# A change to a kernel

A Trainium2 kernel in raw Bass. Each change is traced through the code before it is run; then its result is given, and at the end why.

## The inputs

The reference program's inputs, by name, type and shape:

~~~text
x: float32 [5120, 64]
adj: float32 [5120, 5120]
L0_gnn_W_u: float32 [64, 64]
L0_gnn_diag_u: float32 [2048]
L0_gnn_par_u: float32 [2]
L0_gnn_W_i: float32 [64, 64]
L0_gnn_diag_i: float32 [3072]
L0_gnn_par_i: float32 [2]
L0_gnn_ln_gamma: float32 [64]
L0_gnn_ln_beta: float32 [64]
L1_gnn_W1: float32 [64, 64]
L1_gnn_wih1: float32 [192, 64]
L1_gnn_whh1: float32 [192, 64]
L1_gnn_bih1: float32 [192]
L1_gnn_bhh1: float32 [192]
L1_gnn_W2: float32 [64, 64]
L1_gnn_wih2: float32 [192, 64]
L1_gnn_whh2: float32 [192, 64]
L1_gnn_bih2: float32 [192]
L1_gnn_bhh2: float32 [192]
~~~

## The kernel

This version passes the check below. Parts that the changes do not touch are left out, as marked.

~~~python
from contextlib import ExitStack
import concourse.bass as bass
from concourse import mybir
F32 = mybir.dt.float32
ALU = mybir.AluOpType
ACT = mybir.ActivationFunctionType
AX = mybir.AxisListType
P = 128
D = 64
N = 5120
G = N // P
CACHED = 4
BLK = 512
GB = BLK // P
NR = N // BLK
NK = (N - CACHED * P) // BLK
LN_EPS = 1e-5
USER_GROUPS = 16
# ... lines 19 to 52 stand in the diff
        for step in order:
            if step[:2] in per:
                n += per[step[:2]]
# ... lines 56 to 77 stand in the diff
    def up(self, instruction, by=1):
        self.n += by
        instruction.then_inc(self.sem, by)
        return self.n
def bass_two_layer_gnn(nc, x, adj, W_u, diag_u, par_u, W_i, diag_i, par_i, gamma, beta,
                       W1, wih1, whh1, bih1, bhh1, W2, wih2, whh2, bih2, bhh2, out):
    steps, chunks = plan_sweeps()
    POOL_X = 3 * PAIRS
    with ExitStack() as ctx:
        def sb(name, shape):
            return ctx.enter_context(nc.sbuf_tensor(name, shape, F32))
        def sem(name):
            return ctx.enter_context(nc.semaphore(name))
        at = sb("at", [P, CACHED, N])
        arena = sb("arena", [P, 14336])
        xs = sb("xs", [P, G, D])
        es = sb("es", [P, G, D])
        y1 = sb("y1", [P, G, D])
        hs = sb("hs", [P, N])
        work = sb("work", [P, 5, BLK])
        outs = sb("outs", [P, 2, GB * D])
        ident = sb("ident", [P, P])
        twice = sb("twice", [P, D])
        w_ui = sb("w_ui", [D, 2, D])
        w_rz = sb("w_rz", [P, 2, P])
        w_n = sb("w_n", [P, 2, P])
        w_12 = sb("w_12", [P, 2, D])
        gam = sb("gam", [P, D])
        bet = sb("bet", [P, D])
        b_ih = sb("b_ih", [P, 2, 2])
        b_hh = sb("b_hh", [P, 2, 2])
        b_rz = sb("b_rz", [P, 2])
        par = sb("par", [P, 2, 2])
        parp = sb("parp", [P, 2])
        dT = sb("dT", [G, P])
# ... lines 113 to 121 stand in the diff
        h0T = y1[:, 0:32, :].rearrange("p (s g) d -> p s (g d)", s=2)
        hT = es[:].rearrange("p g d -> p (g d)")
        y2 = es
        scratch = [hs[:, :].rearrange("p (s f) -> p s f", s=10),
                   arena[:, NSTAGE * 2048:NSTAGE * 2048 + 5120].rearrange("p (s f) -> p s f", s=10)]
        ps = ctx.enter_context(nc.psum_tensor("ps", [P, 8, BLK], F32))
        Z_BANK, TP_BANK = 5, 6
        s_x = sem("x_loaded")
        s_w = sem("weights_loaded")
        s_idg = sem("identity_on_pool")
        s_id = sem("identity_ready")
        s_dve = sem("dve_steps")
        s_dve2 = sem("dve_mid_steps")
        s_act = sem("act_steps")
        s_act2 = sem("act_mid_steps")
# ... lines 137 to 147 stand in the diff
        s_p2 = sem("block_product_done")
        s_stage = [sem(f"chunk_loaded_{i}") for i in range(NSTAGE)]
        s_turn = sem("chunk_transposed")
        s_used = sem("chunk_used")
# ... lines 152 to 160 left out
        s_r = sem("rows_done")
        s_y = sem("rows_kept")
# ... lines 163 to 165 left out
        s_out = [sem(f"stored_{i}") for i in range(2)]
        weight_loads = [
            (dT[0:USER_GROUPS, :], diag_u.rearrange("(g p) -> g p", p=P)),
            (dT[USER_GROUPS:G, :], diag_i.rearrange("(g p) -> g p", p=P)),
            (par[:, 0, :], par_u.partition_broadcast(P)),
# ... lines 171 to 188 stand in the diff
            return ap.rearrange("p (h g d) -> p h g d", h=2, g=4)
        def spread(col):
            return col.rearrange("p (h g o) -> p h g o", h=2, o=1).broadcast_to([P, 2, 4, D])
        def spread3(col):
            return col.rearrange("p (g o) -> p g o", o=1).broadcast_to([P, 8, D])
# ... lines 194 to 201 left out
        def quarters(ap):
            return ap.rearrange("p (q j b) -> p q j b", q=4, b=32)
        last_of = {s[2 if s[0] == "chunk" else 1]: s for s in steps if s[0] in ("chunk", "cached")}
        block = ctx.enter_context(nc.Block())
# ... lines 206 to 221 stand in the diff
                    sp.wait_ge(s_turn, n - NSTAGE + 1)
                rows = adj[R * BLK:(R + 1) * BLK, :].rearrange("(i a) c -> a i c", a=32)
                for q in range(4):
                    sp.dma_start(incoming[32 * q:32 * q + 32, slot].rearrange("p (i c) -> p i c", c=P),
# ... lines 226 to 236 stand in the diff
                pool.wait_ge(s_act, setup_at["act", "norm", "c", c])
                xv = pair(xs, c)
                n = done.up(nc.gpsimd.tensor_tensor(xv, xv, eight(scratch[0][:, 5 + c, :]), ALU.add))
                pool.wait_ge(s_pool, n)
                for h in range(2):
                    v = xs[:, 20 * h + 4 * c:20 * h + 4 * c + 4, :]
                    done.up(nc.gpsimd.tensor_tensor(
# ... lines 244 to 251 stand in the diff
                    nc.scalar.activation(sc[:, 5 + c, :], sc[:, c, :], ACT.Square).then_inc(s_a, 1)
                elif stage == "b":
                    nc.scalar.activation(stat[:, c, 2, :], stat[:, c, 1, :], ACT.Sqrt, bias=eps[:], scale=1.0 / D
                                         ).then_inc(s_a, 1)
                else:
                    nc.scalar.activation(sc[:, 5 + c, :], sc[:, c, :], ACT.Relu).then_inc(s_a, 1)
            for kind, stage, c in SETUP:
                if kind == "norm":
                    norm_step(stage, c, setup_at["dve", "norm", stage, c], s_dve, s_act, scratch[0])
                elif kind == "keep":
                    act.wait_ge(s_pe, setup_at["pe", "turn", "", c])
                    if c >= 2:
# ... lines 264 to 294 stand in the diff
                    for h in range(2):
                        nc.scalar.activation(hs[D:P, (h * 20 + 4 * c) * P:(h * 20 + 4 * c + 4) * P],
                                             ps[D:P, 4 + h, :], ACT.Copy).then_inc(s_act2, 1)
# ... lines 298 to 316 stand in the diff
                    act.wait_ge(s_hv, t + 1)
                    if t < NR:
                        nc.scalar.activation(hs[D:P, cols], work[D:P, 2, :], ACT.Relu)
                        nc.scalar.activation(in_group_order(R, work[D:P, 0, :]), quarters(work[D:P, 2, :]), ACT.Relu
                                             ).then_inc(s_h, 1)
                    else:
# ... lines 323 to 338 stand in the diff
                    if R > 1:
                        act.wait_ge(s_m2k, R - 1)
                    nc.scalar.activation(work[0:D, 4, :], ps[D:P, 2 + R % 2, :], ACT.Copy).then_inc(s_m2t, 1)
            for i in range(2):
                act.wait_ge(s_out[i], 16 * (NR // 2))
        @block.vector
# ... lines 345 to 367 stand in the diff
                if stg == "a":
                    n = cnt.up(nc.vector.tensor_reduce(st[:, 0, :], src, AX.X, ALU.add))
                    dve.wait_ge(cnt.sem, n)
                    n = cnt.up(nc.vector.tensor_scalar(st[:, 0, :], st[:, 0, :], -1.0 / D, None, ALU.mult))
                    dve.wait_ge(cnt.sem, n)
                    if len(src.shape) == 4:
                        cnt.up(nc.vector.tensor_tensor(eight(sc[:, c, :]), src, spread(st[:, 0, :]), ALU.add))
                    else:
                        cnt.up(nc.vector.tensor_tensor(sc[:, c, :].rearrange("p (g d) -> p g d", d=D), src,
                                                       spread3(st[:, 0, :]), ALU.add))
                elif stg == "b":
                    dve.wait_ge(s_a, a_done)
                    cnt.up(nc.vector.tensor_reduce(st[:, 1, :], sc[:, 5 + c, :].rearrange("p (g d) -> p g d", d=D),
                                                   AX.X, ALU.add))
                else:
                    dve.wait_ge(s_a, a_done)
                    n = cnt.up(nc.vector.reciprocal(st[:, 3, :], st[:, 2, :]))
                    dve.wait_ge(cnt.sem, n)
                    v = sc[:, c, :].rearrange("p (g d) -> p g d", d=D)
                    cnt.up(nc.vector.tensor_tensor(v, v, spread3(st[:, 3, :]), ALU.mult))
            dve.wait_ge(s_x, 16)
            for kind, stage, c in SETUP:
                if kind == "norm":
# ... lines 391 to 396 stand in the diff
                        g0 = 20 * h + 4 * c
                        last = nc.vector.tensor_tensor(
                            es[:, g0:g0 + 4, :],
                            ps[:, 4, h * 4 * D:(h + 1) * 4 * D].rearrange("p (g d) -> p g d", d=D),
                            coef[:, g0:g0 + 4].rearrange("p (g o) -> p g o", o=1).broadcast_to([P, 4, D]), ALU.mult)
                    n = own.up(last)
                    dve.wait_ge(s_dve, n)
# ... lines 404 to 441 stand in the diff
                    if kind == "norm1" and stage == "c":
                        dve.wait_ge(s_dve2, mid.n)
                        v = sc[:, c, :].rearrange("p (g d) -> p g d", d=D)
                        n = mid.up(nc.vector.tensor_tensor(v, v, rows_of(gam[:]), ALU.mult))
                        dve.wait_ge(s_dve2, n)
                        dve.wait_ge(s_pool, POOL_X)
                        mid.up(nc.vector.tensor_tensor(pair(xs, c), eight(sc[:, c, :]), pair(xs, c), ALU.add))
                elif kind == "keep_y":
                    dve.wait_ge(s_pe2, mid_at["pe", "y", "", c])
                    mid.up(nc.vector.tensor_copy(pair(y1, c), eight(ps[:, 3, :])))
            assert mid.n == mid_at["dve"]
            def turn_chunk(n):
                slot, to = n % NSTAGE, n % NTURN
                dve.wait_ge(s_stage[slot], 64 * (n // NSTAGE + 1))
# ... lines 456 to 461 left out
            dve.wait_ge(s_pe2, mid_at["pe", "turn", "", PAIRS - 1])
            turn_chunk(0)
            turn_chunk(1)
            for step in steps:
# ... lines 466 to 481 stand in the diff
                                                            op0=ALU.add, op1=ALU.mult))
# ... lines 483 to 490 stand in the diff
                    nc.vector.tensor_tensor(work[D:P, 2, :], work[D:P, 2, :], work[D:P, 3, :], ALU.add
# ... lines 492 to 502 stand in the diff
                    R = step[1]
                    dve.wait_ge(s_m2t, R)
                    nc.vector.tensor_tensor(hs[0:D, R * BLK:(R + 1) * BLK], ps[0:D, 2 + R % 2, :], work[0:D, 4, :],
                                            ALU.add).then_inc(s_m2k, 1)
# ... lines 507 to 522 stand in the diff
                    if c >= 2:
                        pe.wait_ge(s_act, setup_at["act", "keep", "", c - 2])
                    for i in range(8):
# ... lines 526 to 615 stand in the diff
                    if c >= 1:
# ... lines 617 to 622 stand in the diff
                    last.then_inc(s_pe2, 1)
                elif kind == "y":
                    pe.wait_ge(s_act2, mid_at["act", "keep", "", c])
                    if c >= 1:
                        pe.wait_ge(s_dve2, mid_at["dve", "keep_y", "", c - 1])
                    for i in range(8):
                        last = mm(ps[:, 3, i * D:(i + 1) * D], work[D:P, 2 * (c % 2) + i // 4, (i % 4) * P:(i % 4 + 1) * P], w_12[D:P, 0, :],
                                  start=True, stop=True)
                    last.then_inc(s_pe2, 1)
            for step in steps:
                if step[0] in ("chunk", "cached"):
                    if step[0] == "chunk":
                        _, n, t, R, k, start = step
# ... lines 636 to 646 stand in the diff
                    second = t < NR and k < R and step[0] == "chunk"
                    if second:
                        pe.wait_ge(s_y, k + 1)
# ... lines 650 to 658 left out
                    if ends:
                        last.then_inc(s_m1, 1)
                    if second:
                        for j in range(GB):
                            h = j % 2
                            last = mm(ps[D * h:D * h + D, 2 + R % 2, :], y2[:, GB * k + j, :],
                                      turned[:, n % NTURN, j, :], start=k == 0 and j < 2,
                                      stop=k == R - 1 and j >= 2, skip_group_check=True)
                    if step[0] == "chunk":
# ... lines 668 to 674 stand in the diff
                    mm(ps[:, 4, :], w_rz[:, l, :], hs[:, R * BLK:(R + 1) * BLK], start=True, stop=True)
                    mm(ps[:, 5, :], w_n[:, l, :], hs[:, R * BLK:(R + 1) * BLK], start=True, stop=True
# ... lines 677 to 683 stand in the diff
                    for j in range(GB):
                        if t < NR:
                            last = mm(ps[:, 6, j * D:(j + 1) * D], work[D:P, 0, j * P:(j + 1) * P], w_12[D:P, 1, :],
                                      start=True, stop=True)
                        else:
                            last = mm(ps[:, 6, j * D:(j + 1) * D], hs[D:P, R * BLK + j * P:R * BLK + (j + 1) * P],
                                      ident[D:P, D:P], start=True, stop=True)
                    last.then_inc(s_r, 1)
# ... lines 692 to 695 left out
def kernel(**inputs):
# ... lines 697 to 702 left out
    for name in _INS:
        a = _np.ascontiguousarray(inputs[name])
        arrays[f"in_{name}_dram"] = a
        args.append(nc.dram_tensor(f"in_{name}_dram", a.shape, _mybir.dt.from_np(a.dtype), kind="ExternalInput").ap())
    for i, (shape, dtype) in enumerate(_OUTS):
        dt = _mybir.dt.from_np(_np.dtype(dtype))
        args.append(nc.dram_tensor(f"out_{i}_dram", shape, dt, kind="ExternalOutput").ap())
# ... lines 710 to 712 left out
~~~

## The check

Each version is built for the chip and then run in the instruction-level simulator with its race detector on. The run must end, and the outputs must be finite and agree with the reference within bounds. A version can fail by a data race, a semaphore race, a deadlock, NaN or inf, wrong values, a read of memory that it has not written, or a refusal by the build. The simulator fills memory that was never written with NaN and refuses most reads of bytes that still belong to an earlier tile. The race detector takes semaphore waits and drains, with what follows from them, as order. Queue order serves between TensorE's matmuls and transposes, except in the row-tile case below; on another engine it does not order a compute instruction's write after an earlier compute instruction's read, whatever the distance. It also counts as data races, when nothing orders them, two engines on one PSUM bank and 32-partition quadrant, reads included; two matmuls from different row tiles of one tiling mode into one bank and quadrant; and two Pool instructions in which different Q7 cores both read or both write the same 16 partitions, the cores being counted from each operand's start partition. A wait on an engine's compute instruction covers its earlier compute instructions. Most reads of SBUF or PSUM bytes last written under another tensor's name are refused, padding included.

## Change 1, to the kernel above

~~~diff
--- before.py
+++ after.py
@@ -19,34 +19,46 @@
 PAIRS = 5
 NSTAGE = 4
 NTURN = 3
+SB = 2 * P
+NSB = N // SB
+PG = 8
+NP = G // PG
+SWEEP3 = [0, 9, 1, 8, 2, 7, 3, 6, 4, 5]
+def block_of(t):
+    return t if t < NR else SWEEP3[t - NR]
 def plan_sweeps():
-    steps, chunks = [], []
+    steps, chunks, late = [], [], []
+    done = 0
     for t in range(2 * NR):
-        R = t % NR
-        if t < NR:
-            ks = [k for k in range(NK) if k != R - 1]
-            items = ks + ["cached"] + ([R - 1] if R > 0 else [])
+        R = block_of(t)
+        if t == 0:
+            items = [0, 5, 1, 6, 2, 7, 3, 8, 4, "cached"]
+        elif t < NR:
+            items = [k for k in range(NK) if k != R - 1] + ["cached", R - 1]
         else:
             items = list(range(R, NK)) + ["cached"]
-        gates_at = 0
-        rows_at = max(0, min(4, len(items) - 2))
+        if t >= 2:
+            while any(step == ("sum", t - 2) for _, _, step in late):
+                steps.append(late.pop(0)[2])
         for i, item in enumerate(items):
             if item == "cached":
                 steps.append(("cached", t, R))
             else:
                 steps.append(("chunk", len(chunks), t, R, item, i == 0))
                 chunks.append((R, item))
-            if t > 0 and i == gates_at:
-                steps.append(("gates", t - 1))
-            if t > 0 and i == rows_at:
-                steps.append(("rows", t - 1))
-                if 1 < t <= NR:
-                    steps.append(("second", t - 1))
-    steps += [("gates", 2 * NR - 1), ("rows", 2 * NR - 1)]
+            done += 1
+            while late and late[0][0] <= done:
+                steps.append(late.pop(0)[2])
+        for name, lag in (("sum", 1), ("gates", 2), ("state", 3), ("rows", 5)):
+            late.append((done + lag, t, (name, t)))
+        if 0 < t < NR:
+            late.append((done + 5, t, ("second", t)))
+    steps += [step for _, _, step in late]
     return steps, chunks
+ONCE = ("diag", "coef", "weights", "keep_weights")
 def skewed(stages, counts):
     order = [(kind, stage, i - lag) for i in range(PAIRS + max(s[2] for s in stages))
-             for kind, stage, lag in stages if 0 <= i - lag < PAIRS]
+             for kind, stage, lag in stages if 0 <= i - lag < PAIRS and (kind not in ONCE or i == lag)]
     at = {}
     for engine, (start, per) in counts.items():
         n = start
@@ -56,22 +68,22 @@
                 at[(engine,) + step] = n
         at[engine] = n
     return order, at
-DVE_SETUP = 7
-PE_SETUP = 2
+DVE_SETUP = 2
 SETUP, setup_at = skewed(
-    [("norm", "a", 0), ("norm", "b", 1), ("norm", "c", 2), ("turn", "", 2), ("keep", "", 2), ("prod", "", 3),
-     ("e", "", 3)],
-    {"dve": (DVE_SETUP, {("norm", "a"): 3, ("norm", "b"): 1, ("norm", "c"): 2, ("e", ""): 2}),
+    [("norm", "a", 0), ("norm", "b", 1), ("norm", "c", 2), ("turn", "", 2), ("keep", "", 2), ("diag", "", 2),
+     ("prod", "", 3),
+     ("coef", "", 3), ("e", "", 3)],
+    {"dve": (DVE_SETUP, {("norm", "a"): 3, ("norm", "b"): 1, ("norm", "c"): 2, ("coef", ""): 2, ("e", ""): 2}),
      "act": (0, {("norm", "a"): 1, ("norm", "b"): 1, ("norm", "c"): 1, ("keep", ""): 1}),
-     "pe": (PE_SETUP, {("turn", ""): 1, ("prod", ""): 1})})
+     "pe": (0, {("diag", ""): 1, ("turn", ""): 1, ("prod", ""): 1})})
 MIDDLE, mid_at = skewed(
-    [("hrows", "", 0), ("norm1", "a", 0), ("norm1", "b", 1), ("norm1", "c", 2), ("norm2", "a", 3), ("norm2", "b", 4),
+    [("hrows", "", 0), ("weights", "", 1), ("keep_weights", "", 1), ("norm1", "a", 0), ("norm1", "b", 1), ("norm1", "c", 2), ("norm2", "a", 3), ("norm2", "b", 4),
      ("norm2", "c", 5), ("turn", "", 5), ("keep", "", 5), ("y", "", 6), ("keep_y", "", 6)],
-    {"dve": (0, {("norm1", "a"): 3, ("norm1", "b"): 1, ("norm1", "c"): 4, ("norm2", "a"): 3, ("norm2", "b"): 1,
+    {"dve": (0, {("keep_weights", ""): 1, ("norm1", "b"): 1, ("norm1", "c"): 4, ("norm2", "a"): 3, ("norm2", "b"): 1,
                  ("norm2", "c"): 2, ("keep_y", ""): 1}),
      "act": (PAIRS, {("norm1", "a"): 1, ("norm1", "b"): 1, ("norm2", "a"): 1, ("norm2", "b"): 1,
                      ("norm2", "c"): 1, ("keep", ""): 4}),
-     "pe": (0, {("hrows", ""): 1, ("turn", ""): 1, ("y", ""): 1})})
+     "pe": (0, {("hrows", ""): 1, ("weights", ""): 1, ("turn", ""): 1, ("y", ""): 1})})
 class Count:
     def __init__(self, sem):
         self.sem, self.n = sem, 0
@@ -113,9 +125,10 @@
         coef = sb("coef", [P, G])
         eps = sb("eps", [P, 1])
         stat = sb("stat", [P, PAIRS, 4, 8])
-        zT = sb("zT", [P, P])
-        zs = sb("zs", [P, 2, D])
-        nat = arena[:, 0:2 * G * P].rearrange("p (s g c) -> p s g c", s=2, g=G)
+        zT = sb("zT", [P, SB])
+        zs = sb("zs", [P, 2, 2, D])
+        centre = sb("centre", [P, P])
+        piece = arena[:, 0:G * SB].rearrange("p (s g c) -> p s g c", s=NP, g=PG)
         incoming = arena[:, 0:NSTAGE * 2048].rearrange("p (s f) -> p s f", s=NSTAGE)
         turned = arena[:, NSTAGE * 2048:(NSTAGE + NTURN) * 2048].rearrange("p (s j i) -> p s j i", s=NTURN, j=GB)
         raw = y1[:, 32:40, :].rearrange("p (w h) d -> p w h d", w=4)
@@ -137,11 +150,12 @@
         s_pe = sem("pe_setup_steps")
         s_pe2 = sem("pe_mid_steps")
         s_pool = sem("pool_steps")
-        s_nat = [sem(f"block_loaded_{i}") for i in range(2)]
+        s_dw = sem("gru_weights_loaded")
+        s_piece = [sem(f"piece_loaded_{i}") for i in range(NP)]
+        s_pu = sem("pieces_used")
         s_tp = sem("transposes_done")
         s_ta = sem("transposes_kept_by_act")
         s_tv = sem("transposes_kept_by_dve")
-        s_zT = sem("z_transposed_done")
         s_zc = sem("z_transposed_copied")
         s_zn = sem("z_rows_done")
         s_z = sem("z_ready")
@@ -171,18 +185,19 @@
             (par[:, 1, :], par_i.partition_broadcast(P)),
             (w_ui[:, 0, :], W_u), (w_ui[:, 1, :], W_i),
             (gam[:], gamma.partition_broadcast(P)), (bet[:], beta.partition_broadcast(P)),
-            (w_12[D:P, 0, :], W1), (w_12[D:P, 1, :], W2),
         ]
+        gru_loads = [(w_12[D:P, 0, :], W1), (w_12[D:P, 1, :], W2)]
         for w, m in enumerate((wih1, whh1, wih2, whh2)):
-            weight_loads += [(raw[:, w, 0, :], m[0:P, :]), (raw[0:D, w, 1, :], m[P:3 * D, :])]
+            gru_loads += [(raw[:, w, 0, :], m[0:P, :]), (raw[0:D, w, 1, :], m[P:3 * D, :])]
         for l, (bi, bh) in enumerate(((bih1, bhh1), (bih2, bhh2))):
-            weight_loads += [
+            gru_loads += [
                 (b_ih[:, l, 0:1], bi[0:P].rearrange("(p o) -> p o", o=1)),
                 (b_hh[:, l, 0:1], bh[0:P].rearrange("(p o) -> p o", o=1)),
                 (b_ih[D:P, l, 1:2], bi[P:3 * D].rearrange("(p o) -> p o", o=1)),
                 (b_hh[0:D, l, 1:2], bh[P:3 * D].rearrange("(p o) -> p o", o=1)),
             ]
         WEIGHTS_IN = 16 * len(weight_loads)
+        GRU_IN = 16 * len(gru_loads)
         def pair(buf, c):
             return buf[:].rearrange("p (h g) d -> p h g d", h=2)[:, :, 4 * c:4 * c + 4, :]
         def eight(ap):
@@ -206,16 +221,15 @@
         @block.sync
         def _(sp):
             sp.dma_start(xs[:], x.rearrange("(g p) d -> p g d", p=P)).then_inc(s_x, 16)
-            def load_block(col, slot):
-                sp.dma_start(nat[:, slot], adj[:, bass.ds(col, P)].rearrange("(g p) c -> p g c", p=P)
-                             ).then_inc(s_nat[slot], 16)
-            load_block(0, 0)
-            load_block(P, 1)
-            with sp.Fori(1, G // 2) as pr:
-                for i in range(2):
-                    sp.wait_ge(s_zT, pr * 2 + (i - 1))
-                    load_block(pr * (2 * P) + i * P, i)
-            sp.wait_ge(s_zT, G)
+            for i in range(NP):
+                sp.dma_start(piece[:, i], adj[PG * P * i:PG * P * (i + 1), 0:SB].rearrange(
+                    "(g p) c -> p g c", p=P)).then_inc(s_piece[i], 16)
+            with sp.Fori(1, NSB) as b:
+                for i in range(NP):
+                    sp.wait_ge(s_pu, b * NP + (i + 1 - NP))
+                    sp.dma_start(piece[:, i], adj[PG * P * i:PG * P * (i + 1), bass.ds(b * SB, SB)].rearrange(
+                        "(g p) c -> p g c", p=P)).then_inc(s_piece[i], 16)
+            sp.wait_ge(s_pu, NP * NSB)
             for n, (R, k) in enumerate(chunks):
                 slot = n % NSTAGE
                 if n >= NSTAGE:
@@ -226,11 +240,19 @@
                                  rows[:, :, k * BLK + q * P:k * BLK + (q + 1) * P]).then_inc(s_stage[slot], 16)
         @block.gpsimd
         def _(pool):
+            for dst, src in weight_loads:
+                pool.dma_start(dst, src).then_inc(s_w, 16)
             own = Count(s_idg)
             n = own.up(nc.gpsimd.memset(ident[:], 0.0))
             pool.wait_ge(s_idg, n)
-            nc.gpsimd.affine_select(out=ident[:], in_=ident[:], compare_op=ALU.not_equal, fill=1.0, base=0,
-                                    pattern=[[-1, P]], channel_multiplier=1).then_inc(s_id, 1)
+            n = own.up(nc.gpsimd.affine_select(out=ident[:], in_=ident[:], compare_op=ALU.not_equal, fill=1.0, base=0,
+                                               pattern=[[-1, P]], channel_multiplier=1))
+            nc.gpsimd.memset(centre[:], 0.0)
+            nc.gpsimd.memset(centre[0:D, 0:D], -1.0 / D)
+            n = own.up(nc.gpsimd.memset(centre[D:P, D:P], -1.0 / D))
+            pool.wait_ge(s_idg, n)
+            nc.gpsimd.tensor_tensor(twice[:], ident[:, 0:D], ident[:, D:P], ALU.add)
+            nc.gpsimd.tensor_tensor(centre[:], centre[:], ident[:], ALU.add).then_inc(s_id, 1)
             pool.wait_ge(s_w, WEIGHTS_IN)
             done = Count(s_pool)
             for c in range(PAIRS):
@@ -244,8 +266,6 @@
                         v, v, bet[:].rearrange("p (g d) -> p g d", g=1).broadcast_to([P, 4, D]), ALU.add))
         @block.scalar
         def _(act):
-            for dst, src in weight_loads:
-                act.dma_start(dst, src).then_inc(s_w, 16)
             def norm_step(stage, c, centred, s_d, s_a, sc):
                 act.wait_ge(s_d, centred)
                 if stage == "a":
@@ -264,31 +284,36 @@
                         act.wait_ge(s_pe, setup_at["pe", "prod", "", c - 2])
                     nc.scalar.activation(h0T[0:D, c % 2, :].rearrange("p (b f) -> p b f", b=2),
                                          ps[0:D, 2 * (c % 2):2 * (c % 2) + 2, :], ACT.Copy).then_inc(s_act, 1)
+            for dst, src in gru_loads:
+                act.dma_start(dst, src).then_inc(s_dw, 16)
             def keep_z(b, half):
                 act.wait_ge(s_zn, b + 1)
-                nc.scalar.activation(zs[:, half, :], ps[:, TP_BANK + 1, 0:D], ACT.Copy).then_inc(s_z, 1)
+                nc.scalar.activation(zs[:, half].rearrange("p j d -> p (j d)"), ps[:, TP_BANK + 1, 0:2 * D], ACT.Copy).then_inc(s_z, 1)
             def keep_transposes(b, slot, first, z_of=None):
-                for s in range(0, 10, 2):
-                    act.wait_ge(s_tp, b * 10 + (s + 1))
+                for s in range(10):
+                    act.wait_ge(s_tp, b * 20 + (2 * s + 1))
                     if s == 0 and not first:
                         act.wait_ge(s_p2, b - 1)
-                    nc.scalar.activation(at[:, slot, s * BLK:(s + 1) * BLK], ps[:, TP_BANK, :], ACT.Copy
+                    nc.scalar.activation(at[:, 2 * slot, s * BLK:(s + 1) * BLK], ps[:, TP_BANK, :], ACT.Copy
                                          ).then_inc(s_ta, 1)
                     if s == 0 and z_of:
                         keep_z(*z_of)
             keep_transposes(0, 0, True)
             keep_transposes(1, 1, True, (0, 0))
-            with act.Fori(2, G - CACHED, 2) as b:
+            with act.Fori(2, NSB, 2) as b:
                 for i in range(2):
                     keep_transposes(b + i, i, False, (b + (i - 1), 1 - i))
-            for b in range(G - CACHED, G):
-                keep_transposes(b, b - (G - CACHED), False, (b - 1, (b - 1) % 2))
-            keep_z(G - 1, (G - 1) % 2)
-            act.wait_ge(s_p2, G)
+            keep_z(NSB - 1, (NSB - 1) % 2)
             for c in range(PAIRS):
+                act.wait_ge(s_p2, NSB + c)
                 nc.scalar.activation(hT[:, c * BLK:(c + 1) * BLK], ps[:, c, :], ACT.Copy).then_inc(s_act2, 1)
             for kind, stage, c in MIDDLE:
-                if kind == "norm2" or (kind == "norm1" and stage != "c"):
+                if kind == "norm1" and stage == "a":
+                    act.wait_ge(s_pe2, mid_at["pe", "hrows", "", c])
+                    nc.scalar.activation(scratch[1][:, 5 + c, :].rearrange("p (h g d) -> p g h d", h=2, d=D),
+                                         ps[:, 6 + c % 2, :].rearrange("p (g h d) -> p g h d", h=2, d=D), ACT.Square
+                                         ).then_inc(s_act2, 1)
+                elif kind == "norm2" or (kind == "norm1" and stage == "b"):
                     norm_step(stage, c, mid_at["dve", kind, stage, c], s_dve2, s_act2, scratch[1])
                 elif kind == "keep":
                     act.wait_ge(s_pe2, mid_at["pe", "turn", "", c])
@@ -298,19 +323,23 @@
                         nc.scalar.activation(in_group_order(c + 5 * h, work[D:P, 2 * (c % 2) + h, :]),
                                              quarters(ps[D:P, 4 + h, :]), ACT.Copy).then_inc(s_act2, 1)
             for step in steps:
-                if step[0] == "gates":
-                    t = step[1]
-                    l, R = t // NR, t % NR
-                    cols = slice(R * BLK, (R + 1) * BLK)
+                if step[0] == "sum":
+                    t = step[1]
                     act.wait_ge(s_m1, t + 1)
                     if t > 0:
                         act.wait_ge(s_m, t)
                     nc.scalar.activation(work[0:D, 0, :], ps[D:P, t % 2, :], ACT.Copy).then_inc(s_mt, 1)
+                elif step[0] == "gates":
+                    t = step[1]
                     act.wait_ge(s_g, t + 1)
                     if t > 0:
                         act.wait_ge(s_hv, t)
-                    nc.scalar.activation(work[:, 1, :], ps[:, 4, :], ACT.Sigmoid, bias=b_rz[:, l:l + 1]
+                    nc.scalar.activation(work[:, 1, :], ps[:, 4, :], ACT.Sigmoid, bias=b_rz[:, t // NR:t // NR + 1]
                                          ).then_inc(s_rz, 1)
+                elif step[0] == "state":
+                    t = step[1]
+                    l, R = t // NR, block_of(t)
+                    cols = slice(R * BLK, (R + 1) * BLK)
                     act.wait_ge(s_u, t + 1)
                     nc.scalar.activation(work[D:P, 3, :], work[D:P, 2, :], ACT.Tanh, bias=b_ih[D:P, l, 1:2]
                                          ).then_inc(s_n, 1)
@@ -323,16 +352,16 @@
                         nc.scalar.activation(hs[D:P, cols], work[D:P, 2, :], ACT.Relu).then_inc(s_h, 1)
                 elif step[0] == "rows":
                     t = step[1]
-                    R = t % NR
-                    act.wait_ge(s_r, t + 1)
+                    R = block_of(t)
                     if t < NR:
+                        act.wait_ge(s_r, t + 1)
                         nc.scalar.activation(y2[:, GB * R:GB * R + GB, :].rearrange("p g d -> p (g d)"),
                                              ps[:, 6, 0:GB * D], ACT.Copy).then_inc(s_y, 1)
                     else:
                         act.wait_ge(s_y, t + 1)
                         act.dma_start(out[R * BLK:(R + 1) * BLK, :].rearrange("(g p) d -> p g d", p=P),
-                                      outs[:, R % 2, :].rearrange("p (g d) -> p g d", d=D)
-                                      ).then_inc(s_out[R % 2], 16)
+                                      outs[:, t % 2, :].rearrange("p (g d) -> p g d", d=D)
+                                      ).then_inc(s_out[t % 2], 16)
                 elif step[0] == "second":
                     R = step[1]
                     act.wait_ge(s_used, last_of[R][1] + 1)
@@ -345,23 +374,7 @@
         def _(dve):
             own = Count(s_dve)
             own.up(nc.vector.memset(eps[:], LN_EPS))
-            n = own.up(nc.vector.memset(w_n[:], 0.0))
-            dve.wait_ge(s_w, WEIGHTS_IN)
-            own.up(nc.vector.tensor_tensor(parp[:], par[:, :, 0], par[:, :, 1], ALU.mult))
-            own.up(nc.vector.tensor_tensor(b_rz[:], b_ih[:, :, 0], b_hh[:, :, 0], ALU.add))
-            dve.wait_ge(s_id, 1)
-            n = own.up(nc.vector.tensor_tensor(twice[:], ident[:, 0:D], ident[:, D:P], ALU.add))
-            dve.wait_ge(s_pe, 2)
-            dve.wait_ge(s_dve, n)
-            last = None
-            for (g0, g1, w) in ((0, USER_GROUPS, 0), (USER_GROUPS, G, 1)):
-                last = nc.vector.tensor_scalar(coef[:, g0:g1], ps[:, 7, g0:g1], parp[:, w:w + 1], None, ALU.mult)
-            own.up(last)
-            for l in range(2):
-                nc.vector.tensor_copy(w_rz[:, l, :], ps[:, 4 + l, 0:P])
-                nc.vector.tensor_copy(w_n[0:D, l, D:P], ps[0:D, 4 + l, P + D:2 * P])
-                last = nc.vector.tensor_copy(w_n[D:P, l, 0:D], ps[D:P, 4 + l, P:P + D])
-            own.up(last)
+            own.up(nc.vector.memset(w_n[:], 0.0))
             assert own.n == DVE_SETUP
             def norm_step(cnt, stg, c, src, s_a, a_done, sc):
                 st = stat[:, c]
@@ -391,6 +404,16 @@
                     before = {"a": None, "b": "a", "c": "b"}[stage]
                     norm_step(own, stage, c, pair(xs, c), s_act,
                               before and setup_at["act", "norm", before, c], scratch[0])
+                elif kind == "coef":
+                    dve.wait_ge(s_w, WEIGHTS_IN)
+                    n = own.up(nc.vector.tensor_tensor(parp[:], par[:, :, 0], par[:, :, 1], ALU.mult))
+                    dve.wait_ge(s_dve, n)
+                    dve.wait_ge(s_pe, setup_at["pe", "diag", "", 0])
+                    nc.vector.tensor_scalar(coef[:, 0:USER_GROUPS], ps[:, 7, 0:USER_GROUPS], parp[:, 0:1], None,
+                                            ALU.mult)
+                    n = own.up(nc.vector.tensor_scalar(coef[:, USER_GROUPS:G], ps[:, 7, USER_GROUPS:G], parp[:, 1:2],
+                                                       None, ALU.mult))
+                    dve.wait_ge(s_dve, n)
                 elif kind == "e":
                     dve.wait_ge(s_pe, setup_at["pe", "prod", "", c])
                     for h in range(2):
@@ -404,38 +427,47 @@
                     own.up(nc.vector.tensor_tensor(pair(es, c), pair(es, c), eight(scratch[0][:, 5 + c, :]), ALU.add))
             assert own.n == setup_at["dve"]
             def keep_transposes(b, slot, first):
-                for s in range(1, 10, 2):
-                    dve.wait_ge(s_tp, b * 10 + (s + 1))
-                    if s == 1 and not first:
+                for s in range(10):
+                    dve.wait_ge(s_tp, b * 20 + (2 * s + 2))
+                    if s == 0 and not first:
                         dve.wait_ge(s_p2, b - 1)
-                    nc.vector.tensor_copy(at[:, slot, s * BLK:(s + 1) * BLK], ps[:, TP_BANK + 1, :]
+                    nc.vector.tensor_copy(at[:, 2 * slot + 1, s * BLK:(s + 1) * BLK], ps[:, TP_BANK + 1, :]
                                           ).then_inc(s_tv, 1)
             def keep_zT(b):
-                dve.wait_ge(s_zT, b + 1)
-                nc.vector.tensor_copy(zT[:], ps[:, Z_BANK, 0:P]).then_inc(s_zc, 1)
+                dve.wait_ge(s_pu, b * NP + NP)
+                nc.vector.tensor_copy(zT[:], ps[:, Z_BANK, 0:SB]).then_inc(s_zc, 1)
             keep_transposes(0, 0, True)
             keep_zT(0)
             keep_transposes(1, 1, True)
-            with dve.Fori(2, G - CACHED, 2) as b:
+            with dve.Fori(2, NSB, 2) as b:
                 for i in range(2):
                     keep_zT(b + (i - 1))
                     keep_transposes(b + i, i, False)
-            for b in range(G - CACHED, G):
-                keep_zT(b - 1)
-                keep_transposes(b, b - (G - CACHED), False)
-            keep_zT(G - 1)
+            keep_zT(NSB - 1)
             mid = Count(s_dve2)
             sc = scratch[1]
             for kind, stage, c in MIDDLE:
-                if kind in ("norm1", "norm2"):
+                if kind == "keep_weights":
+                    dve.wait_ge(s_pe2, mid_at["pe", "weights", "", 0])
+                    nc.vector.tensor_tensor(b_rz[:], b_ih[:, :, 0], b_hh[:, :, 0], ALU.add)
+                    for l in range(2):
+                        nc.vector.tensor_copy(w_rz[:, l, :], ps[:, 5, l * 2 * P:l * 2 * P + P])
+                        nc.vector.tensor_copy(w_n[0:D, l, D:P], ps[0:D, 5, l * 2 * P + P + D:l * 2 * P + 2 * P])
+                        last = nc.vector.tensor_copy(w_n[D:P, l, 0:D], ps[D:P, 5, l * 2 * P + P:l * 2 * P + P + D])
+                    mid.up(last)
+                elif kind in ("norm1", "norm2"):
+                    if kind == "norm1" and stage == "a":
+                        continue
                     if stage == "a":
-                        if kind == "norm1":
-                            dve.wait_ge(s_pe2, mid_at["pe", "hrows", "", c])
-                            src = ps[:, 6 + c % 2, :].rearrange("p (g h d) -> p h g d", h=2, d=D)
-                        else:
-                            dve.wait_ge(s_dve2, mid_at["dve", "norm1", "c", c])
-                            src = pair(xs, c)
-                        norm_step(mid, "a", c, src, None, None, sc)
+                        dve.wait_ge(s_dve2, mid_at["dve", "norm1", "c", c])
+                        norm_step(mid, "a", c, pair(xs, c), None, None, sc)
+                    elif kind == "norm1" and stage == "c":
+                        dve.wait_ge(s_act2, mid_at["act", "norm1", "b", c])
+                        n = mid.up(nc.vector.reciprocal(stat[:, c, 3, :], stat[:, c, 2, :]))
+                        dve.wait_ge(s_dve2, n)
+                        mid.up(nc.vector.tensor_tensor(
+                            eight(sc[:, c, :]), ps[:, 6 + c % 2, :].rearrange("p (g h d) -> p h g d", h=2, d=D),
+                            spread(stat[:, c, 3, :]), ALU.mult))
                     else:
                         norm_step(mid, stage, c, None, s_act2,
                                   mid_at["act", kind, "a" if stage == "b" else "b", c], sc)
@@ -466,16 +498,19 @@
                 if step[0] == "chunk":
                     if step[1] + 2 < len(chunks):
                         turn_chunk(step[1] + 2)
-                elif step[0] == "gates":
-                    t = step[1]
-                    l, R = t // NR, t % NR
+                elif step[0] == "sum":
+                    t = step[1]
+                    R = block_of(t)
                     cols = slice(R * BLK, (R + 1) * BLK)
                     dve.wait_ge(s_mt, t + 1)
-                    if t > NR:
+                    if t >= NR and R > 0:
                         n = g.up(nc.vector.tensor_tensor(work[0:D, 0, :], work[0:D, 0, :], hs[0:D, cols], ALU.add))
                         dve.wait_ge(s_gd, n)
                     nc.vector.tensor_tensor(hs[0:D, cols], ps[0:D, t % 2, :], work[0:D, 0, :], ALU.add
                                             ).then_inc(s_m, 1)
+                elif step[0] == "gates":
+                    t = step[1]
+                    l = t // NR
                     dve.wait_ge(s_rz, t + 1)
                     n = g.up(nc.vector.scalar_tensor_tensor(out=work[D:P, 2, :], in0=ps[0:D, 5, :],
                                                             scalar=b_hh[0:D, l, 1:2], in1=work[0:D, 1, :],
@@ -483,8 +518,12 @@
                     dve.wait_ge(s_gd, n)
                     nc.vector.tensor_tensor(work[D:P, 2, :], ps[D:P, 5, :], work[D:P, 2, :], ALU.add
                                             ).then_inc(s_u, 1)
+                elif step[0] == "state":
+                    t = step[1]
+                    R = block_of(t)
                     dve.wait_ge(s_n, t + 1)
-                    n = g.up(nc.vector.tensor_tensor(work[D:P, 2, :], hs[D:P, cols], work[D:P, 3, :], ALU.subtract))
+                    n = g.up(nc.vector.tensor_tensor(work[D:P, 2, :], hs[D:P, R * BLK:(R + 1) * BLK],
+                                                     work[D:P, 3, :], ALU.subtract))
                     dve.wait_ge(s_gd, n)
                     n = g.up(nc.vector.tensor_tensor(work[D:P, 2, :], work[D:P, 2, :], work[D:P, 1, :], ALU.mult))
                     dve.wait_ge(s_gd, n)
@@ -492,11 +531,11 @@
                                             ).then_inc(s_hv, 1)
                 elif step[0] == "rows" and step[1] >= NR:
                     t = step[1]
-                    R = t % NR
+                    R = block_of(t)
                     dve.wait_ge(s_r, t + 1)
-                    if R >= 2:
-                        dve.wait_ge(s_out[R % 2], 16 * (R // 2))
-                    nc.vector.tensor_tensor(outs[:, R % 2, :], ps[:, 6, 0:GB * D],
+                    if t >= NR + 2:
+                        dve.wait_ge(s_out[t % 2], 16 * ((t - NR) // 2))
+                    nc.vector.tensor_tensor(outs[:, t % 2, :], ps[:, 6, 0:GB * D],
                                             xs[:, GB * R:GB * R + GB, :].rearrange("p g d -> p (g d)"), ALU.add
                                             ).then_inc(s_y, 1)
                 elif step[0] == "second":
@@ -507,16 +546,7 @@
         @block.tensor
         def _(pe):
             mm = nc.tensor.matmul
-            pe.wait_ge(s_w, WEIGHTS_IN)
             pe.wait_ge(s_id, 1)
-            mm(ps[:, 7, 0:G], dT[:, :], ident[0:G, 0:G], start=True, stop=True).then_inc(s_pe, 1)
-            for l in range(2):
-                ih, hh = raw[:, 2 * l], raw[:, 2 * l + 1]
-                mm(ps[0:D, 4 + l, 0:P], ih[:, 0, :], ident[:, :], start=True, stop=True)
-                mm(ps[D:P, 4 + l, 0:P], hh[:, 0, :], ident[:, :], start=True, stop=True)
-                mm(ps[0:D, 4 + l, P + D:2 * P], ih[0:D, 1, :], ident[0:D, 0:D], start=True, stop=True)
-                last = mm(ps[D:P, 4 + l, P:P + D], hh[0:D, 1, :], ident[0:D, 0:D], start=True, stop=True)
-            last.then_inc(s_pe, 1)
             for kind, _, c in SETUP:
                 if kind == "turn":
                     pe.wait_ge(s_act, setup_at["act", "norm", "c", c])
@@ -526,90 +556,93 @@
                         last = mm(ps[0:D, 2 * (c % 2) + i // 4, (i % 4) * P:(i % 4 + 1) * P],
                                   scratch[0][:, 5 + c, i * D:(i + 1) * D], ident[:, :], start=True, stop=True)
                     last.then_inc(s_pe, 1)
+                elif kind == "diag":
+                    pe.wait_ge(s_w, WEIGHTS_IN)
+                    mm(ps[:, 7, 0:G], dT[:, :], ident[0:G, 0:G], start=True, stop=True).then_inc(s_pe, 1)
                 elif kind == "prod":
                     pe.wait_ge(s_act, setup_at["act", "keep", "", c])
-                    pe.wait_ge(s_dve, setup_at["dve", "e", "", c - 1] if c else DVE_SETUP)
+                    if c:
+                        pe.wait_ge(s_dve, setup_at["dve", "e", "", c - 1])
                     for i in range(8):
                         last = mm(ps[:, 4, i * D:(i + 1) * D], h0T[0:D, c % 2, i * P:(i + 1) * P],
                                   w_ui[:, 0 if group_of(c, i) < USER_GROUPS else 1, :], start=True, stop=True)
                     last.then_inc(s_pe, 1)
-            def h_products(b, slot, half, first, last_block, which):
-                done = None
-                for m in which:
-                    h, bank = m % 2, m // 2
-                    done = mm(ps[D * h:D * h + D, bank, :], zs[:, half, :],
-                              at[:, slot, (h * 5 + bank) * BLK:(h * 5 + bank + 1) * BLK],
-                              start=first, stop=last_block, skip_group_check=True)
+            def h_products(slot, half, s, first, last_block):
+                bank, j = s // 2, s % 2
+                for h in range(2):
+                    done = mm(ps[D * h:D * h + D, bank, :], zs[:, half, j, :],
+                              at[:, 2 * slot + j, (h * 5 + bank) * BLK:(h * 5 + bank + 1) * BLK],
+                              start=first and j == 0, stop=last_block and j == 1, skip_group_check=True)
                 return done
             def z_rows(b):
                 pe.wait_ge(s_zc, b + 1)
-                mm(ps[:, TP_BANK + 1, 0:D], zT[:], twice[:], start=True, stop=True, skip_group_check=True
-                   ).then_inc(s_zn, 1)
-            def iteration(b, slot, buf, nat_wait, prev):
+                for j in range(2):
+                    last = mm(ps[:, TP_BANK + 1, j * D:(j + 1) * D], zT[:, j * P:(j + 1) * P], twice[:],
+                              start=True, stop=True, skip_group_check=True)
+                last.then_inc(s_zn, 1)
+            def turn_quad(b, s, j, signal=None):
+                for i in range(4):
+                    g = 4 * s + i
+                    last = nc.tensor.transpose(ps[:, TP_BANK + j, i * P:(i + 1) * P],
+                                               piece[:, g // PG, g % PG, j * P:(j + 1) * P], ident[:])
+                last.then_inc(s_tp, 1)
+            def iteration(b, prev=None, very_first=False):
                 for s in range(10):
-                    if s == 0:
-                        pe.wait_ge(s_nat[buf], nat_wait)
                     if s % 2 == 0:
-                        pe.wait_ge(s_ta, b * 5 + s // 2)
+                        pe.wait_ge(s_piece[s // 2], b * 16 + 16)
+                    if not (very_first and s == 0):
+                        pe.wait_ge(s_ta, b * 10 + s)
+                    turn_quad(b, s, 0)
+                    if not (very_first and s == 0):
+                        pe.wait_ge(s_tv, b * 10 + s)
+                    if s == 0 and prev:
+                        z_rows(b - 1)
                     else:
-                        pe.wait_ge(s_tv, b * 5 + s // 2)
-                        if s == 1:
-                            pe.wait_ge(s_z, b)
-                    for i in range(4):
-                        last = nc.tensor.transpose(ps[:, TP_BANK + s % 2, i * P:(i + 1) * P],
-                                                   nat[:, buf, 4 * s + i, :], ident[:])
-                    last.then_inc(s_tp, 1)
-                    if s == 0:
-                        pe.wait_ge(s_tv, b * 5)
-                        z_rows(b - 1)
+                        turn_quad(b, s, 1)
                     for i in range(4):
                         g = 4 * s + i
-                        last = mm(ps[D * (g % 2):D * (g % 2) + D, Z_BANK, 0:P], es[:, g, :], nat[:, buf, g, :],
-                                  start=g < 2, stop=g >= G - 2, skip_group_check=True)
-                    if s == 9:
-                        last.then_inc(s_zT, 1)
+                        last = mm(ps[D * (g % 2):D * (g % 2) + D, Z_BANK, 0:SB], es[:, g, :],
+                                  piece[:, g // PG, g % PG, :], start=g < 2, stop=g >= G - 2, skip_group_check=True)
                     if s % 2 == 1:
-                        done = h_products(b - 1, prev[0], prev[1], prev[2], False, (s - 1, s))
+                        last.then_inc(s_pu, 1)
+                    if s == 0 and prev:
+                        pe.wait_ge(s_z, b)
+                        turn_quad(b, s, 1)
+                    if prev:
+                        done = h_products(prev[0], prev[0], s, prev[1], False)
                         if s == 9:
                             done.then_inc(s_p2, 1)
             pe.wait_ge(s_dve, setup_at["dve"])
+            iteration(0, very_first=True)
+            iteration(1, prev=(0, True))
+            with pe.Fori(2, NSB, 2) as b:
+                for i in range(2):
+                    iteration(b + i, prev=(1 - i, False))
+            pe.wait_ge(s_ta, 10 * NSB)
+            pe.wait_ge(s_tv, 10 * NSB)
+            z_rows(NSB - 1)
+            pe.wait_ge(s_z, NSB)
             for s in range(10):
-                if s == 0:
-                    pe.wait_ge(s_nat[0], 16)
-                if s >= 2:
-                    if s % 2 == 0:
-                        pe.wait_ge(s_ta, s // 2)
-                    else:
-                        pe.wait_ge(s_tv, s // 2)
-                for i in range(4):
-                    last = nc.tensor.transpose(ps[:, TP_BANK + s % 2, i * P:(i + 1) * P], nat[:, 0, 4 * s + i, :],
-                                               ident[:])
-                last.then_inc(s_tp, 1)
-                for i in range(4):
-                    g = 4 * s + i
-                    last = mm(ps[D * (g % 2):D * (g % 2) + D, Z_BANK, 0:P], es[:, g, :], nat[:, 0, g, :],
-                              start=g < 2, stop=g >= G - 2, skip_group_check=True)
-            last.then_inc(s_zT, 1)
-            iteration(1, 1, 1, 16, prev=(0, 0, True))
-            with pe.Fori(2, G - CACHED, 2) as b:
-                for i in range(2):
-                    iteration(b + i, i, i, b * 8 + 16, prev=(1 - i, 1 - i, False))
-            for b in range(G - CACHED, G):
-                slot = b - (G - CACHED)
-                iteration(b, slot, b % 2, 16 * (b // 2 + 1), prev=(1 if slot == 0 else slot - 1, (b - 1) % 2, False))
-            pe.wait_ge(s_ta, 5 * G)
-            pe.wait_ge(s_tv, 5 * G)
-            z_rows(G - 1)
-            pe.wait_ge(s_z, G)
-            h_products(G - 1, CACHED - 1, (G - 1) % 2, False, True, range(10)).then_inc(s_p2, 1)
+                done = h_products((NSB - 1) % 2, (NSB - 1) % 2, s, False, True)
+                if s % 2 == 1:
+                    done.then_inc(s_p2, 1)
             for kind, _, c in MIDDLE:
                 if kind == "hrows":
                     pe.wait_ge(s_act2, c + 1)
                     if c >= 2:
-                        pe.wait_ge(s_dve2, mid_at["dve", "norm1", "a", c - 2])
+                        pe.wait_ge(s_dve2, mid_at["dve", "norm1", "c", c - 2])
                     for i in range(GB):
                         last = mm(ps[:, 6 + c % 2, i * P:(i + 1) * P], hT[:, c * BLK + i * P:c * BLK + (i + 1) * P],
-                                  ident[:, :], start=True, stop=True)
+                                  centre[:, :], start=True, stop=True)
+                    last.then_inc(s_pe2, 1)
+                elif kind == "weights":
+                    pe.wait_ge(s_dw, GRU_IN)
+                    for l in range(2):
+                        ih, hh, o = raw[:, 2 * l], raw[:, 2 * l + 1], l * 2 * P
+                        mm(ps[0:D, 5, o:o + P], ih[:, 0, :], ident[:, :], start=True, stop=True)
+                        mm(ps[D:P, 5, o:o + P], hh[:, 0, :], ident[:, :], start=True, stop=True)
+                        mm(ps[0:D, 5, o + P + D:o + 2 * P], ih[0:D, 1, :], ident[0:D, 0:D], start=True, stop=True)
+                        last = mm(ps[D:P, 5, o + P:o + P + D], hh[0:D, 1, :], ident[0:D, 0:D], start=True, stop=True)
                     last.then_inc(s_pe2, 1)
                 elif kind == "turn":
                     pe.wait_ge(s_act2, mid_at["act", "norm2", "c", c])
@@ -617,6 +650,7 @@
                         pe.wait_ge(s_act2, mid_at["act", "keep", "", c - 1])
                     else:
                         pe.wait_ge(s_act2, PAIRS)
+                        pe.wait_ge(s_dve2, mid_at["dve", "keep_weights", "", 0])
                     for i in range(8):
                         last = mm(ps[D:P, 4 + i // 4, (i % 4) * P:(i % 4 + 1) * P],
                                   scratch[1][:, 5 + c, i * D:(i + 1) * D], ident[:, :], start=True, stop=True)
@@ -636,11 +670,11 @@
                         pe.wait_ge(s_turn, n + 1)
                     else:
                         _, t, R = step
-                        k, start = NK, t == 2 * NR - 1
+                        k, start = NK, t >= NR and R == NR - 1
                     if t == 0:
                         pe.wait_ge(s_dve2, mid_at["dve", "keep_y", "", k % PAIRS])
                     elif t >= NR:
-                        pe.wait_ge(s_y, min(k, NR - 1) + 1)
+                        pe.wait_ge(s_y, k + 1)
                     if start and t >= 2:
                         pe.wait_ge(s_m, t - 1)
                     ys = y1 if t < NR else y2
@@ -668,7 +702,7 @@
                         last.then_inc(s_used, 1)
                 elif step[0] == "gates":
                     t = step[1]
-                    l, R = t // NR, t % NR
+                    l, R = t // NR, block_of(t)
                     pe.wait_ge(s_m, t + 1)
                     if t >= 1:
                         pe.wait_ge(s_u, t)
@@ -677,7 +711,7 @@
                        ).then_inc(s_g, 1)
                 elif step[0] == "rows":
                     t = step[1]
-                    R = t % NR
+                    R = block_of(t)
                     pe.wait_ge(s_h, t + 1)
                     if t >= 1:
                         pe.wait_ge(s_y, t)
~~~

### Trace

1. Hunks in order.
- Plan: `SB`=256, `NSB`=20, `PG`=8, `NP`=5; steps split into sum/gates/state/rows/second; `SWEEP3` order.
- `SETUP` gains diag, coef; `MIDDLE` gains weights, keep_weights; `DVE_SETUP`=2.
- `zT` [P,256], `zs` [P,2,2,D], new `centre`, `piece` over arena[0:10240].
- Semaphores `s_dw`, `s_piece`, `s_pu`; `s_nat`, `s_zT` go. `gru_loads` is split off.
- SP loads pieces. Pool issues `weight_loads` and builds `centre`, `twice`.
- ACT: late `gru_loads`, bank 6 into `at[:,2*slot]`, Square straight from banks 6/7.
- DVE: coef (bank 7), bank 7 into `at[:,2*slot+1]`, keep_weights (bank 5), norm1 c from banks 6/7.
- PE: diag, `turn_quad`, weights into bank 5, hrows against `centre`, changed `s_y` wait.

2. Pool setup. `memset(centre[:], 0.0)` is followed at once by `memset(centre[0:D, 0:D], ...)` and `memset(centre[D:P, D:P], ...)` with no wait. Are the overlapping writes ordered?
- Counted from the start partition, the first memset has core k writing partitions 16k..16k+15, so cores 4..7 write 64..127.
- The third memset starts at partition 64, so cores 0..3 write 64..127.
- Different cores write the same 16 partitions in two Pool instructions. The only wait, `pool.wait_ge(s_idg, n)` with n=3, comes after both. The earlier wait (n=1) precedes both.
- The Trainium skill, GPSIMD Engine Reference, states that consecutive Pool instructions are no barrier between Q7 cores.
- The bytes also overlap (columns 64..127). The check counts this pair as a data race on every schedule.
- The first and second memsets are a further write after write with no wait, on the same cores.
- The following `tensor_tensor(twice)` and `tensor_tensor(centre)` start at partition 0 and sit behind the wait on 3, which covers `affine_select`; `s_id` rides the later one.

3. Setup counts. SETUP at i=2: norm a2, b1, c0, turn0, keep0, diag; at i=3: ..., turn1, keep1, prod0, coef, e0. PE: turn0=1, diag=2, turn1=3, prod0=4.
- coef waits on `s_w`, its own `parp`, and `s_pe` 2 before reading bank 7. The two counted increments match `("coef",""): 2`.
- Bank 7 is next written in iteration 0, behind `s_dve >= setup_at["dve"]`.
- `w_ui` is read by prod0 after diag's `s_w` wait on PE. Pool still waits on `WEIGHTS_IN` before using `bet`.
- The removed wait `s_dve >= DVE_SETUP` at prod0 protected banks 4/5 for the weight copies, which have moved. `eps` is covered through ACT's `s_dve` wait in norm b.

4. GRU loads. `raw` is y1 groups 32..39 and `h0T` is groups 0..31, so they are disjoint. PE weights waits on `GRU_IN`. DVE keep_weights waits on `s_pe2` for weights, which carries `s_dw` for `b_ih` and `b_hh`. `keep_y` c=3 overwrites groups 32..35, after y(3), which follows weights on PE and is awaited through `s_pe2`.

5. Piece ring. `s_pu` rises at odd s, five times per block.
- SP at b=1, i=0 waits for 5+1-5=1, raised at s=1 of block 0 by the matmul on g=7, the last reader of piece 0 together with the earlier transposes.
- At s=0 the delayed `turn_quad(b,0,1)` reads piece 0 before s=1, so it is covered.
- At b=19, i=4 the wait is 95, the end of block 18. The final wait is 100=5×20.
- PE waits on `s_piece[i] >= 16b+16`, with one DMA in flight per semaphore.

6. Transpose ring. `s_tp` gets two per s, j=0 then j=1. ACT waits 20b+2s+1 for bank 6, and DVE waits 20b+2s+2 for bank 7.
- PE waits `s_ta`, `s_tv >= 10b+s`, the copy of the previous step.
- At s=0 of b=1: `z_rows(0)` follows `s_tv >= 10` and `s_zc >= 1`. DVE's `keep_zT(0)` needs `s_pu >= 5`, already reached.
- ACT copies quad 0 (`s_tp` 21), then `keep_z` reads bank 7 after `s_zn`. PE rewrites bank 7 only after `s_z >= b`. DVE's read waits for 22, later still.
- Bank 5 is restarted at g=0 after the `s_zc` wait.
- `at` slots: ACT and DVE wait `s_p2 >= b-1`, raised at the end of iteration b-1, which consumed block b-2 of the same slot.
- `zs[:, half]` is rewritten in `keep_z` behind `s_zn`, a later PE instruction than its previous readers.
- At the end slot 0 holds block 18 and slot 1 block 19, which are column groups 36..39 in `at[0..3]`, as "cached" needs.

7. Final products. `s_p2` is 19 after the loop, then 20..24 at s=1,3,..,9, finishing banks 0..4. ACT waits 20+c for bank c while PE writes bank c+1, a different bank. `start=first and j == 0` clears only that bank's two quadrants per h.

8. MIDDLE. The order is i=0: hrows0, n1a0; i=1: hrows1, weights, keep_weights, n1a1, n1b0; i=2: hrows2, n1a2, n1b1, n1c0.
- hrows2 waits for DVE n1c0. On DVE that needs ACT n1b0, which needs DVE n1b0; all are issued before n1a2, so there is no cycle.
- DVE reads bank 6 after ACT n1b0, which follows the Square of bank 6. ACT's next read of bank 6 (n1a2) waits for hrows2.
- For c=1, DVE n1c1 waits for ACT n1b1 and reads bank 7. ACT n1a3 waits for hrows3.
- hrows0 overwrites bank 6 and hrows1 bank 7 after `s_ta` 200 and `s_z` 20.
- weights writes bank 5 after `s_zc` 20. Its matmuls mix K=128 and K=64 tiles, all from row 0.
- The DVE counts are n1c = 2+2 = 4 and n1a = 0, matching the table.
- `hT @ centre` subtracts the mean per 64-column half, as intended.
- ACT writes `scratch[1]` (arena 8192 and up), overlapping piece 4 (8192..10240). Its last PE read precedes `s_p2` 20, which ACT has awaited.

9. Sweeps. For t=0 there are ten items, so done=10, and sum, gates, state, rows fall at 11, 12, 13, 15, inside t=1.
- For t=11 (R=9) the items are only ["cached"], and `start` is true through `R == NR-1`.
- At t=10 (R=0), the chunk k waits `s_y >= k+1`. The cached item has k=9 and waits for 10, which rows(9) raises after item 5, ahead of the tenth item.
- `work[D:P,2]` reuse needs state(t) before gates(t+1) in order; `late` is first in, first out, so the order is kept.
- The `t == 0` start logic, the `turn_chunk` waits and the product operands lie partly in lines left out and are not judged.
- `outs[:, t%2]` waits 16×((t-10)//2): t=12 gives 16, t=19 gives 64, and the final wait is 80.

10. Weighing. The rings and counts in steps 3 to 9 close on printed lines as far as they are shown. The fault in step 2 comes at the very start of the kernel and does not depend on timing: two unsynchronised Pool memsets of `centre`, with different cores writing partitions 64..127. The version is expected to fail there as a data race.

Verdict before the run: it fails with a data race (chance of passing: 10 in 100).

### Result

The version failed with a data race.

~~~text
RaceCondition: Single-core race (core 0)
WRITE(centre) without proper synchronization with prior op WRITE(centre) which is Pool instruction #16, but this WRITE is only synchronized with Pool instructions through #13.
Prior Instruction I-792 :  PL Memset out=[dt.float32@centre_set:[[128, 128], [1, 128]]] mode=Const constant=0 
Current Instruction I-793 :  PL Memset out=[dt.float32@centre_set:[[128, 64], [1, 64]]] mode=Const constant=3162505216 
~~~

## Trying a fix

Step 2 found it, as its further pair: I-792 is the full `memset(centre[:], 0.0)` and is Pool #16. I-793, the 64-by-64 write, is `memset(centre[0:D, 0:D], ...)`, synchronized only through #13. The repair needs one counted wait ahead of both quarter writes, which also cures the cross-core pair.

~~~diff
--- before.py
+++ after.py
@@ -248,5 +248,6 @@
             n = own.up(nc.gpsimd.affine_select(out=ident[:], in_=ident[:], compare_op=ALU.not_equal, fill=1.0, base=0,
                                                pattern=[[-1, P]], channel_multiplier=1))
-            nc.gpsimd.memset(centre[:], 0.0)
+            n = own.up(nc.gpsimd.memset(centre[:], 0.0))
+            pool.wait_ge(s_idg, n)
             nc.gpsimd.memset(centre[0:D, 0:D], -1.0 / D)
             n = own.up(nc.gpsimd.memset(centre[D:P, D:P], -1.0 / D))
~~~

The zeroing now raises `s_idg` to 3, and both quarter writes follow a wait for 3. They touch separate partitions, so they need no order between them; the later wait becomes 4 through `own` and still covers both and `affine_select`. Apart from the earlier wait (n=1), no other printed line waits on `s_idg`, so no count breaks. The main risk is a second fault that this early stop hid, in the much rewritten rings, the middle phase or the sweeps, partly on lines left out. Chance of passing: 80 in 100.

The patched version passed the check.

The pass confirms that ordering the zeroing before both quarter writes removes the reported race, and no second fault showed in the check; the patched version was not run on a chip. The patch cures the fault and keeps the whole change. It only makes the two quarter writes wait for the zeroing and the compute instructions that precede it on Pool; the quarter writes touch disjoint bytes and still have no order between them. No other printed place needs the same mending.

## Why change 1 failed

The deciding rule comes from the check: outside TensorE, a write over bytes that an earlier instruction of the same engine wrote needs a semaphore wait or a drain, and queue order does not count. Before the change there was no `centre`. The printed Pool sequences of that kind each had a wait: `pool.wait_ge(s_idg, n)` between the `memset` of `ident` and `affine_select`, and `pool.wait_ge(s_pool, n)` between the two additions into `xs`.

The Trainium skill, GPSIMD Engine Reference, says that each core starts the next instruction as soon as it finishes its share of the last, and warns of cross-core reads. The reported pair shares cores, so the message is stricter than that warning. Whether a chip could land this pair's writes out of order is not settled. The pair with `memset(centre[D:P, D:P], ...)`, written by different cores, is a real hazard on trn2.

The trace in hindsight. The trace forecast the right class and the right tensor, but led with another pair than the one reported: step 10 weighed "different cores writing partitions 64..127". The reported pair is the one that step 2 listed as "a further write after write with no wait, on the same cores"; that line decided it. The pair with the third memset is a fault too, though the run stopped before it, and the patched version orders both with one wait. Step 8 is false in one place: ACT writes only `scratch[1][:, 5 + c, :]`, arena 10752 and up, which does not overlap piece 4. The overlapping slots `sc[:, c, :]` are written by DVE, behind its `s_act2` wait on ACT, so the order claimed there still holds. The failing run did not test steps 3 to 9. The patched version's pass agrees with their conclusion that the rings and counts close. It also ran the `t == 0` start logic and the `turn_chunk` waits, which step 9 left unjudged, and no fault showed there.

To carry over. When an instruction outside TensorE writes bytes that an earlier instruction of the same engine wrote, as a partial memset after a full one does, look for a semaphore wait or a drain that orders the two; the check flags such a pair on Pool even when the same cores write both. On Pool, look also for different cores that write the same 16 partitions, counted from each operand's start partition, even where the bytes do not overlap.
